# A change to a kernel

A Trainium2 kernel in Tile. Each change is traced through the code before it is run; then its result is given, and at the end why.

## The inputs

The reference program's inputs, by name, type and shape:

~~~text
x: float32 [2, 1024, 256]
ctx_1024: float32 [2, 64, 256]
mask_BxSxS2_bk1: bool [2, 1024, 64]
L0_attn_w_q: float32 [16, 256, 64]
L0_attn_w_k: float32 [16, 256, 64]
L0_attn_w_v: float32 [16, 256, 64]
L0_attn_w_o: float32 [1024, 256]
L0_xattn_W_kv: float32 [256, 512]
L0_xattn_b_kv: float32 [512]
L0_xattn_W_q: float32 [256, 256]
L0_xattn_b_q: float32 [256]
L0_xattn_W1: float32 [256, 1024]
L0_xattn_b1: float32 [1024]
L0_xattn_W2: float32 [1024, 256]
L0_xattn_b2: float32 [256]
L0_ffn_Wr: float32 [256, 8]
L0_ffn_br: float32 [8]
L0_ffn_W1: float32 [8, 256, 1024]
L0_ffn_b1: float32 [8, 1024]
L0_ffn_W2: float32 [8, 1024, 256]
L0_ffn_b2: float32 [8, 256]
L1_attn_W_qkv: float32 [256, 768]
L1_attn_b_qkv: float32 [768]
L1_attn_W_proj: float32 [256, 256]
L1_attn_b_proj: float32 [256]
L1_xattn_wq: float32 [256, 256]
L1_xattn_wk: float32 [256, 256]
L1_xattn_wv: float32 [256, 256]
L1_xattn_wo: float32 [256, 256]
L1_ffn_clip_x: float32 [1]
L1_ffn_clip_down: float32 [1]
L1_ffn_w_gate: float32 [704, 256]
L1_ffn_w_up: float32 [704, 256]
L1_ffn_w_down: float32 [256, 704]
~~~

## The kernel

This version passes the check below. Parts that the changes do not touch are left out, as marked.

~~~python
from contextlib import ExitStack
import concourse.bass as bass
import concourse.tile as tile
from concourse import mybir, bass_isa
from concourse.masks import make_identity
from concourse._compat import with_exitstack
F32 = mybir.dt.float32
BF16 = mybir.dt.bfloat16
U8 = mybir.dt.uint8
AF = mybir.ActivationFunctionType
ALU = mybir.AluOpType
AX = mybir.AxisListType
P = 128
B, S, D = 2, 1024, 256
T = B * S
NG = 4
GT = T // NG
SK = 64
E = 8
EPS = 1e-5
QMAX = 127.0
MAGIC = 12582912.0
R_XK, R_XQ, R_XB1, R_MB1, R_LQ, R_LK = 0, 2, 4, 12, 76, 80
class Decoder:
    def __init__(self, ctx, tc, t):
        self.ctx, self.tc, self.nc, self.t = ctx, tc, tc.nc, t
        self.n_evac = 0
        pool = lambda name, bufs, **kw: ctx.enter_context(tc.tile_pool(name=name, bufs=bufs, **kw))
        self.const = pool("const", 1)
        self.wp = pool("weights", 4)
        self.xp = pool("x", 6)
        self.rp = pool("r", 4)
        self.sm = pool("small", 4)
        self.ps_s = pool("ps_s", 2, space=bass.MemoryType.PSUM)
        self.ps_t = pool("ps_t", 3, space=bass.MemoryType.PSUM)
        self.ps_a = pool("ps_a", 1, space=bass.MemoryType.PSUM)
    def wide(self):
        return self.ps_s.tile([P, 2, 512], F32, tag="s", name="wide")
    def bank(self):
        return self.ps_t.tile([P, 512], F32, tag="t", name="bank")
    def acc(self):
        return self.ps_a.tile([P, 512], F32, tag="a", name="acc")
    def evac(self, out, in_, scale=None):
        nc = self.nc
        self.n_evac += 1
        if self.n_evac % 2:
            if scale is None:
                nc.vector.tensor_copy(out, in_)
            else:
                nc.vector.tensor_scalar(out, in_, scale, None, ALU.mult)
        elif scale is None:
            nc.scalar.copy(out, in_)
        else:
            nc.scalar.activation(out, in_, AF.Copy, scale=scale)
    def weight(self, src, parts, cols):
        w = self.wp.tile([P, 2048], F32, tag="w", name="w")
        v = w[:, : parts * cols].rearrange("p (a c) -> p a c", a=parts)
        if src is not None:
            self.nc.sync.dma_start(v, src)
        return v
    def setup(self):
        nc, t, const = self.nc, self.t, self.const
        self.ident = const.tile([P, P], F32, name="ident")
        make_identity(nc, self.ident)
        self.identb = const.tile([P, P], BF16, name="identb")
        nc.vector.tensor_copy(self.identb, self.ident)
        self.nhalf = const.tile([P, 4], F32, name="nhalf")
        nc.gpsimd.memset(self.nhalf, -0.5)
        self.x = []
        for g in range(NG):
            xg = self.xp.tile([P, 4, D], F32, tag="x", name="xg")
            b, h = divmod(g, 2)
            nc.sync.dma_start(
                xg, t["x"][b, h * GT : (h + 1) * GT, :].rearrange("(i p) d -> p i d", p=P)
            )
            self.x.append(xg)
        rows = const.tile([P, P], F32, name="rows")
        nc.gpsimd.memset(rows, 0.0)
        q = nc.scalar
        q.dma_start(rows[R_XK : R_XK + 2, :], t["L0_xattn_b_kv"][0:D].rearrange("(r c) -> r c", c=P))
        q.dma_start(rows[R_XQ : R_XQ + 2, :], t["L0_xattn_b_q"].rearrange("(r c) -> r c", c=P))
        q.dma_start(rows[R_XB1 : R_XB1 + 8, :], t["L0_xattn_b1"].rearrange("(r c) -> r c", c=P))
        q.dma_start(rows[R_MB1 : R_MB1 + 64, :], t["L0_ffn_b1"].rearrange("e (r c) -> (e r) c", c=P))
        for r, lo in ((R_LQ, 0), (R_LK, D)):
            q.dma_start(
                rows[r : r + 4, :].rearrange("g (j i) -> g j i", i=32)[:, :, 0:16],
                t["L1_attn_b_qkv"][lo : lo + D].rearrange("(g j i) -> g j i", g=4, i=16),
            )
        ps = self.bank()
        nc.tensor.transpose(ps[:, 0:P], rows, self.ident)
        self.cols = const.tile([P, P], F32, name="cols")
        nc.vector.tensor_copy(self.cols, ps[:, 0:P])
        def row(name, src, n):
            r = const.tile([P, n], F32, name=name)
            q.dma_start(r, src.partition_broadcast(P))
            return r
        self.xbv = row("xbv", t["L0_xattn_b_kv"][D : 2 * D], D)
        self.xb2 = row("xb2", t["L0_xattn_b2"], D)
        self.br = row("br", t["L0_ffn_br"], E)
        self.lbv = row("lbv", t["L1_attn_b_qkv"][2 * D : 3 * D], D)
        self.lbp = row("lbp", t["L1_attn_b_proj"], D)
        self.clip = const.tile([P, 2], F32, name="clip")
        q.dma_start(self.clip[:, 0:1], t["L1_ffn_clip_x"].partition_broadcast(P))
        q.dma_start(self.clip[:, 1:2], t["L1_ffn_clip_down"].partition_broadcast(P))
        self.mb2 = const.tile([E, D], F32, name="mb2")
        q.dma_start(self.mb2, t["L0_ffn_b2"])
        ctxn = const.tile([P, D], F32, name="ctxn")
        q.dma_start(ctxn, t["ctx_1024"].rearrange("b s d -> (b s) d"))
        ps = self.bank()
        for c in range(2):
            nc.tensor.transpose(ps[:, c * P : (c + 1) * P], ctxn[:, c * P : (c + 1) * P], self.ident)
        self.ctxT = const.tile([P, 2, P], F32, name="ctxT")
        nc.vector.tensor_copy(self.ctxT.rearrange("p a c -> p (a c)"), ps[:, 0 : 2 * P])
    def transposed(self, xg):
        nc = self.nc
        xT = self.xp.tile([P, 2, GT], F32, tag="xT", name="xT")
        for c in range(2):
            ps = self.bank()
            for i in range(4):
                nc.tensor.transpose(
                    ps[:, i * P : (i + 1) * P], xg[:, i, c * P : (c + 1) * P], self.ident
                )
            self.evac(xT[:, c, :], ps)
        return xT
    def layernorm(self, r):
        nc = self.nc
        mv = self.sm.tile([P, 4, 2], F32, tag="mv", name="mv")
        for i in range(4):
            st = self.sm.tile([P, 6], F32, tag="st", name="st")
            nc.vector.bn_stats(st, r[:, i, :])
            nc.vector.bn_aggr(mv[:, i, :], st)
        ve = self.sm.tile([P, 4], F32, tag="ve", name="ve")
        nc.vector.tensor_scalar(ve, mv[:, :, 1], EPS, None, ALU.add)
        rstd = self.sm.tile([P, 4], F32, tag="rstd", name="rstd")
        nc.gpsimd.tensor_tensor(rstd, ve, self.nhalf, ALU.pow)
        x = self.xp.tile([P, 4, D], F32, tag="x", name="xg")
        for i in range(4):
            nc.vector.tensor_scalar(
                x[:, i, :], r[:, i, :], mv[:, i, 0:1], rstd[:, i : i + 1], ALU.subtract, ALU.mult
            )
        return x
    def attention(self, b, pools, G, hp, wq, wk, wv, xT, scale, bq=None, bk=None, bv=None):
        nc = self.nc
        st = P // hp
        ptp, pp, qkp, vp, aop = pools
        aoT = aop.tile([P, G, S], F32, tag="aoT", name="aoT")
        units = []
        for g in range(G):
            for qb in range(4):
                for j in range(0, hp, 2):
                    units.append((g, qb, j))
        made = {}
        def project(g):
            cols = slice(g * P, (g + 1) * P)
            out = []
            for w, bias, by in ((wq, bq, scale), (wk, bk, None)):
                d = qkp.tile([P, S], F32, tag="qk", name="qk")
                ps = self.wide()
                for blk in range(2):
                    for c in range(2):
                        nc.tensor.matmul(
                            ps[:, blk, :], lhsT=w[:, c, cols], rhs=xT[2 * b + blk][:, c, :],
                            start=c == 0, stop=c == 1,
                        )
                flat = ps.rearrange("p a c -> p (a c)")
                if bias is None:
                    self.evac(d, flat, by)
                else:
                    nc.vector.tensor_scalar(
                        d, flat, self.cols[:, bias + g : bias + g + 1], by or 1.0, ALU.add, ALU.mult
                    )
                out.append(d)
            v = vp.tile([P, 8, P], F32, tag="v", name="v")
            ps = self.wide().rearrange("p a (k c) -> p (a k) c", c=P)
            for kt in range(8):
                for c in range(2):
                    nc.tensor.matmul(
                        ps[:, kt, :],
                        lhsT=xT[2 * b + kt // 4][:, c, (kt % 4) * P : (kt % 4 + 1) * P],
                        rhs=wv[:, c, cols], start=c == 0, stop=c == 1,
                    )
            if bv is None:
                self.evac(v, ps)
            else:
                nc.vector.tensor_tensor(
                    v, ps, bv[:, cols].unsqueeze(1).to_broadcast([P, 8, P]), ALU.add
                )
            return (*out, v)
        def softmax(unit, qt):
            g, qb, j = unit
            qT, kT, _ = made[g]
            q0 = qb * 256 + qt * P
            sc = [self.wide(), self.wide()]
            for kb in range(2):
                for h in range(2):
                    rows = slice((j + h) * st, (j + h + 1) * st)
                    nc.tensor.matmul(
                        sc[h][:, kb, :], lhsT=qT[rows, q0 : q0 + P],
                        rhs=kT[rows, kb * 512 : (kb + 1) * 512], start=True, stop=True,
                    )
            out = []
            for h in range(2):
                nm = self.sm.tile([P, 1], F32, tag="nm", name="nm")
                nc.vector.tensor_reduce(nm, sc[h], AX.XY, ALU.max, negate=True)
                p = pp.tile([P, S], F32, tag="p", name="p")
                sum_ = self.sm.tile([P, 1], F32, tag="sum", name="sum")
                nc.scalar.activation(
                    p, sc[h].rearrange("p a c -> p (a c)"), AF.Exp, bias=nm, accum_out=sum_
                )
                rs = self.sm.tile([P, 1], F32, tag="rs", name="rs")
# ... lines 211 to 213 left out
            return out
        def turn(p, pT, qt):
            for half in range(2):
                ps = self.bank()
                for k in range(4):
                    kt = half * 4 + k
                    nc.tensor.transpose(
                        ps[:, k * P : (k + 1) * P], p[:, kt * P : (kt + 1) * P], self.ident
                    )
                self.evac(
                    pT[:, half * 4 : half * 4 + 4, qt * P : (qt + 1) * P],
                    ps.rearrange("p (k q) -> p k q", q=P),
                )
        state = {}
        def finish(unit, qt, probs):
            g, qb, j = unit
            if qt == 0:
                state["pT"] = [ptp.tile([P, 8, 256], F32, tag="pT", name="pT") for _ in range(2)]
# ... lines 232 to 247 left out
        steps = [(u, qt) for u in units for qt in range(2)]
        made[0] = project(0)
        last = None
        for n, (u, qt) in enumerate(steps):
# ... lines 252 to 258 left out
        return aoT
    def projected(self, aT, wo, nchunk, i0):
        ps = self.acc().rearrange("p (i d) -> p i d", i=2)
        for i in range(2):
            for c in range(nchunk):
                self.nc.tensor.matmul(
                    ps[:, i, :], lhsT=aT[:, c, (i0 + i) * P : (i0 + i + 1) * P], rhs=wo[:, c, :],
                    start=c == 0, stop=c == nchunk - 1,
                )
        return ps
    def after_attention(self, b, aoT, wo, G, residual):
        for h in range(2):
            g = 2 * b + h
            r = self.rp.tile([P, 4, D], F32, tag="r", name="r")
            for i in range(0, 4, 2):
                ps = self.projected(aoT, wo, G, h * 4 + i)
                residual(g, i, r[:, i : i + 2, :], ps)
            self.x[g] = self.layernorm(r)
    def attention_pools(self, s):
        return [
            s.enter_context(self.tc.tile_pool(name=n, bufs=k))
            for n, k in (("pT", 3), ("p", 3), ("qk", 4), ("v", 2), ("aoT", 1))
        ]
    def l0_attn(self):
        nc, t = self.nc, self.t
        xT = [self.transposed(x) for x in self.x]
# ... lines 285 to 293 left out
        wo = self.weight(t["L0_attn_w_o"].rearrange("(g p) d -> p g d", p=P), 8, D)
        def residual(g, i, r, ps):
            nc.vector.scalar_tensor_tensor(
                r.rearrange("p i d -> p (i d)"),
                self.x[g][:, i : i + 2, :].rearrange("p i d -> p (i d)"), 2.0,
                ps.rearrange("p i d -> p (i d)"), ALU.mult, ALU.add,
            )
        nxT = [None] * NG
# ... lines 302 to 308 left out
        self.xT = nxT
    def l0_xattn(self):
# ... lines 311 to 315 left out
        with ExitStack() as s:
            one = s.enter_context(self.tc.tile_pool(name="xa1", bufs=1))
            two = s.enter_context(self.tc.tile_pool(name="xa2", bufs=2))
            kT = one.tile([P, 2, P], F32, name="xkT")
            v = one.tile([SK, B, D], F32, name="xv")
# ... lines 321 to 344 left out
            for g in range(NG):
                b = g // 2
                xT = self.xT[g]
                xb = self.rp.tile([P, 4, D], F32, tag="r", name="r")
# ... lines 349 to 351 left out
                qT = two.tile([P, 2, GT], F32, name="xqT")
# ... lines 353 to 371 left out
                nm = self.sm.tile([P, 4], F32, tag="nm4", name="nm4")
                nc.vector.tensor_reduce(nm, sc, AX.X, ALU.max, negate=True)
                p = two.tile(wide4, F32, name="xp")
                nc.vector.tensor_tensor(p, sc, nm.unsqueeze(2).to_broadcast(wide4), ALU.add)
                nc.scalar.activation(p, p, AF.Exp)
                sum_ = self.sm.tile([P, 4], F32, tag="sum4", name="sum4")
                nc.vector.tensor_reduce(sum_, p, AX.X, ALU.add)
                rs = self.sm.tile([P, 4], F32, tag="rs4", name="rs4")
# ... lines 380 to 384 left out
                pT = two.tile([SK, GT], F32, name="xpT")
# ... lines 386 to 391 left out
                oT = two.tile([P, 2, GT], F32, name="xoT")
                self.evac(oT, ps)
                hT = two.tile([P, 8, GT], F32, name="xhT")
# ... lines 395 to 407 left out
                for i in range(0, 4, 2):
                    ps = self.projected(hT, w2, 8, i)
                    nc.vector.tensor_tensor(xb[:, i : i + 2, :], ps, xb[:, i : i + 2, :], ALU.add)
                self.x[g] = self.layernorm(xb)
                nxT.append(self.transposed(self.x[g]))
            self.xT = nxT
    def entmax(self, pool):
        nc, t = self.nc, self.t
        NT = T // P
        full = [P, NT, E]
        wr = pool.tile([P, 2, E], F32, name="wr")
        nc.sync.dma_start(wr, t["L0_ffn_Wr"].rearrange("(c p) e -> p c e", p=P))
        ps = self.acc()[:, 0 : NT * E].rearrange("p (n e) -> p n e", e=E)
        for n in range(NT):
            for c in range(2):
                nc.tensor.matmul(
                    ps[:, n, :], lhsT=self.xT[n // 4][:, c, (n % 4) * P : (n % 4 + 1) * P],
                    rhs=wr[:, c, :], start=c == 0, stop=c == 1,
                )
        xs = pool.tile(full, F32, name="xs")
        nc.vector.tensor_tensor(xs, ps, self.br.unsqueeze(1).to_broadcast(full), ALU.add)
        nc.vector.tensor_scalar(xs, xs, 0.5, None, ALU.mult)
        small = lambda name: pool.tile([P, NT], F32, name=name)
        mx, lo, dm, tau, f_lo, sum_, pr = map(small, ("mx", "lo", "dm", "tau", "flo", "esum", "pr"))
        u = pool.tile(full, F32, name="u")
        p = pool.tile(full, F32, name="gates")
        def power(at):
            nc.vector.tensor_tensor(u, xs, at.unsqueeze(2).to_broadcast(full), ALU.subtract)
            nc.vector.scalar_tensor_tensor(p, u, 0.0, u, ALU.max, ALU.mult)
            nc.vector.tensor_reduce(sum_, p, AX.X, ALU.add)
        nc.vector.tensor_reduce(mx, xs, AX.X, ALU.max)
        nc.vector.tensor_scalar(lo, mx, -1.0, None, ALU.add)
        nc.vector.tensor_scalar(dm, mx, -((1.0 / E) ** 0.5), None, ALU.add)
        nc.vector.tensor_tensor(dm, dm, lo, ALU.subtract)
        power(lo)
        nc.vector.tensor_scalar(f_lo, sum_, -1.0, None, ALU.add)
        for _ in range(25):
            nc.vector.tensor_scalar(dm, dm, 0.5, None, ALU.mult)
            nc.vector.tensor_tensor(tau, lo, dm, ALU.add)
            power(tau)
            nc.vector.scalar_tensor_tensor(pr, sum_, -1.0, f_lo, ALU.add, ALU.mult)
            nc.vector.scalar_tensor_tensor(pr, pr, 0.0, dm, ALU.is_ge, ALU.mult)
            nc.vector.tensor_tensor(lo, lo, pr, ALU.add)
        nc.vector.reciprocal(sum_, sum_)
        nc.vector.tensor_tensor(u, p, sum_.unsqueeze(2).to_broadcast(full), ALU.mult)
        nc.vector.scalar_tensor_tensor(p, u, 1e-9, u, ALU.is_gt, ALU.mult)
        return p
    def l0_ffn(self):
        nc, t = self.nc, self.t
        with ExitStack() as s:
            one = s.enter_context(self.tc.tile_pool(name="moe1", bufs=1))
            two = s.enter_context(self.tc.tile_pool(name="moe2", bufs=3))
            gates = self.entmax(one)
            accs = []
            def begin():
                gT = one.tile([E, T], F32, name="gT")
                for h in range(4):
                    ps = self.bank()
                    for i in range(4):
                        nc.tensor.transpose(
                            ps[0:E, i * P : (i + 1) * P], gates[:, h * 4 + i, :], self.ident
                        )
                    self.evac(gT[:, h * GT : (h + 1) * GT], ps[0:E, :])
                for g in range(NG):
                    a = self.rp.tile([P, 4, D], F32, tag="r", name="r")
                    for i in range(0, 4, 2):
                        ps = self.acc().rearrange("p (i d) -> p i d", i=2)
                        for k in range(2):
                            n = g * 4 + i + k
                            nc.tensor.matmul(
                                ps[:, k, :], lhsT=gT[:, n * P : (n + 1) * P], rhs=self.mb2,
                                start=True, stop=True,
                            )
                        nc.vector.tensor_tensor(
                            a[:, i : i + 2, :], ps, self.x[g][:, i : i + 2, :], ALU.add
                        )
                    accs.append(a)
            def hidden(e, g, w1):
                hT = two.tile([P, 8, GT], F32, name="mhT")
                for f in range(0, 8, 2):
                    ps = self.wide()
                    for k in range(2):
                        for c in range(2):
                            nc.tensor.matmul(
                                ps[:, k, :], lhsT=w1[:, c, (f + k) * P : (f + k + 1) * P],
                                rhs=self.xT[g][:, c, :], start=c == 0, stop=c == 1,
                            )
                    for k in range(2):
                        col = R_MB1 + e * 8 + f + k
                        bias = self.cols[:, col : col + 1]
                        if f == 0 and k == 0:
                            nc.vector.tensor_scalar(
                                hT[:, f + k, :], ps[:, k, :], bias, 0.0, ALU.add, ALU.max
                            )
                        else:
                            nc.scalar.activation(hT[:, f + k, :], ps[:, k, :], AF.Relu, bias=bias)
                return hT
            def gather(e, g, hT, w2):
                if not accs:
                    begin()
                for i in range(0, 4, 2):
                    ps = self.projected(hT, w2, 8, i)
                    for k in range(2):
                        a = accs[g][:, i + k, :]
                        nc.vector.scalar_tensor_tensor(
                            a, ps[:, k, :], gates[:, g * 4 + i + k, e : e + 1], a, ALU.mult, ALU.add
                        )
            last = None
            for e in range(E):
                w1 = self.weight(t["L0_ffn_W1"][e].rearrange("(c p) f -> p c f", p=P), 2, 4 * D)
                w2 = self.weight(t["L0_ffn_W2"][e].rearrange("(f p) d -> p f d", p=P), 8, D)
                for g in range(NG):
                    hT = hidden(e, g, w1)
                    if last is not None:
                        gather(*last)
                    last = (e, g, hT, w2)
            gather(*last)
            for g in range(NG):
                self.x[g] = self.layernorm(accs[g])
            self.xT = [self.transposed(x) for x in self.x]
    def l1_attn(self):
        nc, t = self.nc, self.t
        wqkv = self.weight(t["L1_attn_W_qkv"].rearrange("(c p) o -> p c o", p=P), 2, 3 * D)
        with ExitStack() as s:
            one = s.enter_context(self.tc.tile_pool(name="la1", bufs=1))
            pools = self.attention_pools(s)
            w = []
            for k in range(3):
                v = self.weight(None, 2, 512)
                nc.gpsimd.memset(v, 0.0)
                nc.gpsimd.tensor_copy(
                    v.rearrange("p c (h i) -> p c h i", i=32)[:, :, :, 0:16],
                    wqkv[:, :, k * D : (k + 1) * D].rearrange("p c (h i) -> p c h i", i=16),
                )
                w.append(v)
            bv = one.tile([P, 512], F32, name="lbvp")
            nc.gpsimd.memset(bv, 0.0)
            nc.gpsimd.tensor_copy(
                bv.rearrange("p (h i) -> p h i", i=32)[:, :, 0:16],
                self.lbv.rearrange("p (h i) -> p h i", i=16),
            )
            wo = one.tile([P, 4, D], F32, name="lwo")
            nc.gpsimd.memset(wo, 0.0)
            for j in range(4):
                nc.sync.dma_start(
                    wo[32 * j : 32 * j + 16, :, :],
                    t["L1_attn_W_proj"].rearrange("(g j i) d -> j i g d", g=4, j=4)[j],
                )
            def residual(g, i, r, ps):
                nc.gpsimd.tensor_tensor(
                    r, self.x[g][:, i : i + 2, :],
                    self.lbp.unsqueeze(1).to_broadcast([P, 2, D]), ALU.add,
                )
                nc.vector.tensor_tensor(r, ps, r, ALU.add)
            nxT = [None] * NG
            for b in range(B):
                aoT = self.attention(b, pools, 4, 4, *w, self.xT, 0.25, R_LQ, R_LK, bv)
                self.after_attention(b, aoT, wo, 4, residual)
                for g in (2 * b, 2 * b + 1):
                    nxT[g] = self.transposed(self.x[g])
            self.xT = nxT
    def l1_xattn(self):
        nc, t = self.nc, self.t
        H = 16
        with ExitStack() as s:
            one = s.enter_context(self.tc.tile_pool(name="lx1", bufs=1))
            two = s.enter_context(self.tc.tile_pool(name="lx2", bufs=2))
            mask = one.tile([P, T // P, SK], U8, name="mask")
            nc.sync.dma_start(
                mask, t["mask_BxSxS2_bk1"].rearrange("b (n p) k -> p (b n) k", p=P)
            )
            keep = one.tile([P, T // P, SK], U8, name="keep")
            nc.vector.tensor_scalar(keep, mask, 0.0, None, ALU.is_equal)
            wT = []
            for name in ("wq", "wk", "wv", "wo"):
                w = two.tile([P, 2, D], F32, name="lxw")
                nc.sync.dma_start(w, t["L1_xattn_" + name].rearrange("(o p) d -> p o d", p=P))
                ps = self.bank()
                for d in range(2):
                    for o in range(2):
                        k = 2 * d + o
                        nc.tensor.transpose(
                            ps[:, k * P : (k + 1) * P], w[:, o, d * P : (d + 1) * P], self.ident
                        )
                v = one.tile([P, 2, D], F32, name=f"lx{name}T")
                self.evac(v.rearrange("p a c -> p (a c)"), ps)
                wT.append(v)
            wqT, wkT, wvT, woT = wT
            ofhead = one.tile([P, 8], F32, name="ofhead")
            nc.vector.tensor_reduce(
                ofhead, self.ident.rearrange("p (h i) -> p h i", i=16), AX.X, ALU.add
            )
            ps = self.bank()
            for m in range(2):
                for c in range(2):
# ... lines 603 to 606 left out
            kT = one.tile([P, 2, P], F32, name="lxkT")
            self.evac(kT.rearrange("p a c -> p (a c)"), ps[:, 0 : 2 * P])
            kblk = one.tile([P, B, 2, 8, SK], F32, name="kblk")
            blk = [P, 8, SK]
            for b in range(B):
                for m in range(2):
                    nc.vector.tensor_tensor(
                        kblk[:, b, m],
                        kT[:, m, b * SK : (b + 1) * SK].unsqueeze(1).to_broadcast(blk),
                        ofhead.unsqueeze(2).to_broadcast(blk), ALU.mult,
                    )
            twice = one.tile([P, 2, B, 2, SK], F32, name="twice")
            for k in range(2):
                nc.vector.tensor_copy(
                    twice[:, :, :, k, :], self.ctxT.rearrange("p c (b k) -> p c b k", b=B)
                )
            ps = self.bank()
            for b in range(B):
                for c in range(2):
# ... lines 626 to 630 left out
            vblk = one.tile([P, B, H, 16], F32, name="vblk")
            nc.gpsimd.memset(vblk, 0.0)
            for k in range(2):
                rows = slice(k * SK, (k + 1) * SK)
                for b in range(B):
                    nc.vector.tensor_copy(
                        vblk[rows, b].rearrange("p (m k) i -> p m k i", k=2)[:, :, k, :],
                        ps[rows, b * D : (b + 1) * D].rearrange("p (m k i) -> p m k i", k=2, i=16)[:, :, k, :],
                    )
            wide = [P, H, SK]
            for g in range(NG):
                b = g // 2
                xT = self.xT[g]
                qT = two.tile([P, 2, GT], F32, name="lxqT")
                ps = self.wide()
                for m in range(2):
                    for c in range(2):
                        nc.tensor.matmul(
                            ps[:, m, :], lhsT=wqT[:, c, m * P : (m + 1) * P], rhs=xT[:, c, :],
                            start=c == 0, stop=c == 1,
                        )
                self.evac(qT, ps, 0.25)
                pT = two.tile([P, 8, GT], F32, name="lxpT")
                for i in range(4):
                    p = two.tile(wide, F32, name="lxp", bufs=3)
                    nc.gpsimd.memset(p, -1e10)
                    ps = self.wide()
                    for m in range(2):
                        nc.tensor.matmul(
                            ps[:, m, :], lhsT=qT[:, m, i * P : (i + 1) * P],
                            rhs=kblk[:, b, m].rearrange("p h k -> p (h k)"), start=True, stop=True,
                        )
                    nc.vector.copy_predicated(
                        p, keep[:, g * 4 + i, :].unsqueeze(1).to_broadcast(wide),
                        ps.rearrange("p m (h k) -> p (m h) k", k=SK),
                    )
                    nm = self.sm.tile([P, H], F32, tag="nmh", name="nmh")
                    nc.vector.tensor_reduce(nm, p, AX.X, ALU.max, negate=True)
                    nc.vector.tensor_tensor(p, p, nm.unsqueeze(2).to_broadcast(wide), ALU.add)
                    nc.scalar.activation(p, p, AF.Exp)
                    sum_ = self.sm.tile([P, H], F32, tag="sumh", name="sumh")
                    nc.vector.tensor_reduce(sum_, p, AX.X, ALU.add)
                    rs = self.sm.tile([P, H], F32, tag="rsh", name="rsh")
                    nc.vector.reciprocal(rs, sum_)
                    nc.gpsimd.tensor_tensor(p, p, rs.unsqueeze(2).to_broadcast(wide), ALU.mult)
                    for half in range(2):
                        tp = self.bank()
                        for k in range(4):
                            m = half * 4 + k
                            nc.tensor.transpose(
                                tp[:, k * P : (k + 1) * P],
                                p[:, 2 * m : 2 * m + 2, :].rearrange("p h k -> p (h k)"), self.ident,
                            )
                        self.evac(
                            pT[:, half * 4 : half * 4 + 4, i * P : (i + 1) * P],
                            tp.rearrange("p (k q) -> p k q", q=P),
                        )
                aoT = two.tile([P, 2, GT], F32, name="lxaoT")
# ... lines 689 to 698 left out
                r = self.rp.tile([P, 4, D], F32, tag="r", name="r")
# ... lines 700 to 705 left out
    def rounded(self, out, v, by, tail):
        nc = self.nc
        nc.vector.tensor_scalar(v, v, by, QMAX, ALU.mult, ALU.min)
        nc.vector.tensor_scalar(v, v, -QMAX - 1.0, MAGIC, ALU.max, ALU.add)
        tail.tensor_scalar(out, v, -MAGIC, 1.0, ALU.add, ALU.mult)
    def l1_ffn(self, out):
        nc, t = self.nc, self.t
        I = 704
        NI = 6
        last = I - 5 * P
        with ExitStack() as s:
            one = s.enter_context(self.tc.tile_pool(name="lf1", bufs=1))
            prep = s.enter_context(ExitStack())
            two = prep.enter_context(self.tc.tile_pool(name="lf2", bufs=2))
            sig = one.tile([P, 2], F32, name="sig")
            nc.scalar.activation(sig, self.clip, AF.Sigmoid)
            def scales(w, n):
                sc = one.tile([P, 2, n], F32, name=f"sc{len(made)}")
                nc.vector.tensor_reduce(sc[:, 0, :], w, AX.X, ALU.max, apply_absolute_value=True)
                nc.vector.tensor_scalar(sc[:, 0, :], sc[:, 0, :], 1.0 / QMAX, None, ALU.mult)
                nc.vector.reciprocal(sc[:, 1, :], sc[:, 0, :])
                return sc[:, 0, :], sc[:, 1, :]
            made = []
            for name in ("w_gate", "w_up"):
                w = two.tile([P, NI, D], F32, name="fw")
# ... lines 731 to 735 left out
                wq = two.tile([P, NI, D], BF16, name="fwq")
                for c in range(NI):
                    self.rounded(wq[:, c, :], w[:, c, :], rc[:, c : c + 1], nc.vector)
                wT = one.tile([P, 2, NI * P], BF16, name=f"{name}T")
                for d in range(2):
                    ps = self.ps_t.tile([P, 1024], BF16, tag="t", name="bankb")
# ... lines 742 to 748 left out
            w = two.tile([P, 2, I], F32, name="fwd")
            nc.sync.dma_start(w, t["L1_ffn_w_down"].rearrange("(c p) i -> p c i", p=P))
            sd, rc = scales(w, 2)
            wq = two.tile([P, 2, I], BF16, name="fwdq")
            for c in range(2):
                self.rounded(wq[:, c, :], w[:, c, :], rc[:, c : c + 1], nc.vector)
            wdT = one.tile([P, NI, D], BF16, name="wdT")
            for c in range(NI):
                n = P if c < NI - 1 else last
                ps = self.ps_t.tile([P, 1024], BF16, tag="t", name="bankb")
# ... lines 759 to 763 left out
            ones = one.tile([P, P], F32, name="ones")
            nc.gpsimd.memset(ones, 1.0)
            ps = self.bank()
            for d in range(2):
                dg = two.tile([P, P], F32, name="dg")
# ... lines 769 to 772 left out
            srow = one.tile([P, D], F32, name="srow")
            self.evac(srow, ps[:, 0:D])
            prep.close()
            def whole_scale(parts, k, name):
                sc = one.tile([P, 4], F32, name=name)
                nc.vector.tensor_reduce(sc[:, 0:1], parts, AX.X, ALU.max)
                nc.gpsimd.partition_all_reduce(sc[:, 1:2], sc[:, 0:1], P, bass_isa.ReduceOp.max)
                nc.vector.tensor_scalar(
                    sc[:, 2:3], sc[:, 1:2], sig[:, k : k + 1], 1.0 / QMAX, ALU.mult, ALU.mult
                )
                nc.vector.reciprocal(sc[:, 3:4], sc[:, 2:3])
                return sc[:, 2:3], sc[:, 3:4]
            xm = one.tile([P, NG], F32, name="xm")
# ... lines 786 to 792 left out
            big = s.enter_context(self.tc.tile_pool(name="lf3", bufs=1))
            two = s.enter_context(self.tc.tile_pool(name="lf4", bufs=2))
            h = big.tile([P, NI, T], F32, name="h")
            hm = one.tile([P, NI * NG], F32, name="hm")
            nc.gpsimd.memset(hm, 0.0)
            for g in range(NG):
                v = two.tile([P, 4, D], F32, name="xv")
                nc.vector.tensor_scalar(v, self.x[g], rx, QMAX, ALU.mult, ALU.min)
                nc.vector.tensor_scalar(v, v, -QMAX - 1.0, MAGIC, ALU.max, ALU.add)
                xq = two.tile([P, 4, D], BF16, name="xq")
                nc.gpsimd.tensor_scalar(xq, v, -MAGIC, 1.0, ALU.add, ALU.mult)
                xqT = two.tile([P, 2, GT], BF16, name="xqT")
                for c in range(2):
                    ps = self.ps_t.tile([P, 1024], BF16, tag="t", name="bankb")
# ... lines 807 to 811 left out
                for c in range(NI):
# ... lines 813 to 820 left out
                    sl = two.tile([P, GT], F32, name="sl")
# ... lines 822 to 834 left out
            for g in range(NG):
                hq = two.tile([P, NI, GT], BF16, name="hq")
# ... lines 837 to 841 left out
                r = self.rp.tile([P, 4, D], F32, tag="r", name="r")
# ... lines 843 to 857 left out
    def store(self, out, g, x):
        b, h = divmod(g, 2)
        self.nc.sync.dma_start(
            out[b, h * GT : (h + 1) * GT, :].rearrange("(i p) d -> p i d", p=P), x
        )
@with_exitstack
def kernel_body(ctx: ExitStack, tc: tile.TileContext, t, out):
    d = Decoder(ctx, tc, t)
    d.setup()
    d.l0_attn()
    d.l0_xattn()
    d.l0_ffn()
    d.l1_attn()
    d.l1_xattn()
    d.l1_ffn(out)
_INS = [
# ... lines 874 to 882 left out
def kernel(**inputs):
# ... lines 884 to 888 left out
    for name in _INS:
        a = np.ascontiguousarray(inputs[name])
        arrays[f"in_{name}"] = a
        t[name] = nc.dram_tensor(
            f"in_{name}", a.shape, mybir.dt.from_np(a.dtype), kind="ExternalInput"
        ).ap()
    out = nc.dram_tensor("out_0", (B, S, D), F32, kind="ExternalOutput").ap()
# ... lines 896 to 900 left out
~~~

## The check

Each version is built for the chip and then run in the instruction-level simulator with its race detector on. The run must end, and the outputs must be finite and agree with the reference within bounds. A version can fail by a data race, a semaphore race, a deadlock, NaN or inf, wrong values, a read of memory that it has not written, or a refusal by the build. The simulator fills memory that was never written with NaN and refuses most reads of bytes that still belong to an earlier tile. Tile gives a tile its slot at its first write; tiles of one tag take their slots in the order in which the code first writes them, while other ready work may be reordered; a deadlock over slots is found when the kernel is built.

## Change 1, to the kernel above

~~~diff
--- before.py
+++ after.py
@@ -7,6 +7,7 @@
 F32 = mybir.dt.float32
 BF16 = mybir.dt.bfloat16
 U8 = mybir.dt.uint8
+F32R = mybir.dt.float32r
 AF = mybir.ActivationFunctionType
 ALU = mybir.AluOpType
 AX = mybir.AxisListType
@@ -20,7 +21,7 @@
 EPS = 1e-5
 QMAX = 127.0
 MAGIC = 12582912.0
-R_XK, R_XQ, R_XB1, R_MB1, R_LQ, R_LK = 0, 2, 4, 12, 76, 80
+R_XK, R_XQ, R_XB1, R_MB1, R_LQ, R_LK = 0, 2, 4, 12, 76, 78
 class Decoder:
     def __init__(self, ctx, tc, t):
         self.ctx, self.tc, self.nc, self.t = ctx, tc, tc.nc, t
@@ -83,8 +84,7 @@
         q.dma_start(rows[R_MB1 : R_MB1 + 64, :], t["L0_ffn_b1"].rearrange("e (r c) -> (e r) c", c=P))
         for r, lo in ((R_LQ, 0), (R_LK, D)):
             q.dma_start(
-                rows[r : r + 4, :].rearrange("g (j i) -> g j i", i=32)[:, :, 0:16],
-                t["L1_attn_b_qkv"][lo : lo + D].rearrange("(g j i) -> g j i", g=4, i=16),
+                rows[r : r + 2, :], t["L1_attn_b_qkv"][lo : lo + D].rearrange("(r c) -> r c", c=P)
             )
         ps = self.bank()
         nc.tensor.transpose(ps[:, 0:P], rows, self.ident)
@@ -527,44 +527,222 @@
             self.xT = [self.transposed(x) for x in self.x]
     def l1_attn(self):
         nc, t = self.nc, self.t
-        wqkv = self.weight(t["L1_attn_W_qkv"].rearrange("(c p) o -> p c o", p=P), 2, 3 * D)
+        w = self.weight(t["L1_attn_W_qkv"].rearrange("(c p) o -> p c o", p=P), 2, 3 * D)
+        wo = self.weight(t["L1_attn_W_proj"].rearrange("(c p) o -> p c o", p=P), 2, D)
         with ExitStack() as s:
-            one = s.enter_context(self.tc.tile_pool(name="la1", bufs=1))
-            pools = self.attention_pools(s)
-            w = []
-            for k in range(3):
-                v = self.weight(None, 2, 512)
-                nc.gpsimd.memset(v, 0.0)
-                nc.gpsimd.tensor_copy(
-                    v.rearrange("p c (h i) -> p c h i", i=32)[:, :, :, 0:16],
-                    wqkv[:, :, k * D : (k + 1) * D].rearrange("p c (h i) -> p c h i", i=16),
-                )
-                w.append(v)
-            bv = one.tile([P, 512], F32, name="lbvp")
-            nc.gpsimd.memset(bv, 0.0)
-            nc.gpsimd.tensor_copy(
-                bv.rearrange("p (h i) -> p h i", i=32)[:, :, 0:16],
-                self.lbv.rearrange("p (h i) -> p h i", i=16),
+            pool = lambda n, k: s.enter_context(self.tc.tile_pool(name=n, bufs=k))
+            one, qkp, stp, ptp, rawp = pool("la1", 1), pool("qk", 1), pool("st", 2), pool("pT", 8), pool("raw", 2)
+            eye = one.tile([P, 32], F32, name="eye32")
+            nc.vector.tensor_reduce(
+                eye, self.ident.rearrange("p (j c) -> p c j", c=32), AX.X, ALU.add
             )
-            wo = one.tile([P, 4, D], F32, name="lwo")
-            nc.gpsimd.memset(wo, 0.0)
-            for j in range(4):
-                nc.sync.dma_start(
-                    wo[32 * j : 32 * j + 16, :, :],
-                    t["L1_attn_W_proj"].rearrange("(g j i) d -> j i g d", g=4, j=4)[j],
-                )
-            def residual(g, i, r, ps):
-                nc.gpsimd.tensor_tensor(
-                    r, self.x[g][:, i : i + 2, :],
-                    self.lbp.unsqueeze(1).to_broadcast([P, 2, D]), ALU.add,
-                )
-                nc.vector.tensor_tensor(r, ps, r, ALU.add)
+            sel = {}
+            for name, at in (("qh", (0, 2)), ("ql", (1, 3)), ("kh", (0, 1)), ("kl", (2, 3))):
+                f = one.tile([P, P], F32, name=f"sel_{name}")
+                nc.gpsimd.memset(f, 0.0)
+                for k in at:
+                    nc.gpsimd.tensor_copy(
+                        f.rearrange("p (a k i) -> p a k i", a=2, k=4)[:, :, k, :],
+                        eye.rearrange("p (a i) -> p a i", a=2),
+                    )
+                sel[name] = one.tile([P, P], F32R, name=f"selr_{name}")
+                nc.vector.tensor_copy(sel[name], f)
+            ones = one.tile([P, P], F32R, name="onesr")
+            f = one.tile([P, P], F32, name="onesf")
+            nc.gpsimd.memset(f, 1.0)
+            nc.vector.tensor_copy(ones, f)
+            cz = []
+            for k in range(2):
+                z = one.tile([P, 4, 2, 64], F32, name=f"cz{k}")
+                nc.gpsimd.memset(z, 0.0)
+                cz.append(z)
+            def project(b, m):
+                parts = {}
+                for name, lo, bias in (("q", 0, R_LQ), ("k", D, R_LK)):
+                    ps = self.wide()
+                    for blk in range(2):
+                        for c in range(2):
+                            nc.tensor.matmul(
+                                ps[:, blk, :], lhsT=w[:, c, lo + m * P : lo + (m + 1) * P],
+                                rhs=self.xT[2 * b + blk][:, c, :], start=c == 0, stop=c == 1,
+                            )
+                    flat = ps.rearrange("p a c -> p (a c)")
+                    col = self.cols[:, bias + m : bias + m + 1]
+                    hi = qkp.tile([P, S], F32R, name=f"{name}h")
+                    nc.scalar.activation(hi, flat, AF.Identity, bias=col)
+                    rest = qkp.tile([P, S], F32R, name=f"{name}l")
+                    nc.vector.scalar_tensor_tensor(
+                        rest, flat, col, hi.bitcast(F32), ALU.add, ALU.subtract
+                    )
+                    parts[name + "h"], parts[name + "l"] = hi, rest
+                return parts
+            def values(b):
+                v = qkp.tile([P, 8, 288], F32, name="v")
+                nc.gpsimd.memset(v, 1.0)
+                heads = v[:, :, 0:272].rearrange("p k (h i) -> p k h i", i=17)
+                for k in range(0, 8, 4):
+                    ps = self.wide()
+                    for kt in range(k, k + 4):
+                        o = ps.rearrange("p a (i c) -> p (a i) c", c=D)[:, kt - k, :]
+                        for c in range(2):
+                            nc.tensor.matmul(
+                                o, lhsT=self.xT[2 * b + kt // 4][:, c, (kt % 4) * P : (kt % 4 + 1) * P],
+                                rhs=w[:, c, 2 * D : 3 * D], start=c == 0, stop=c == 1,
+                            )
+                    for kt in range(k, k + 4):
+                        o = ps.rearrange("p a (i c) -> p (a i) c", c=D)[:, kt - k, :]
+                        nc.vector.tensor_tensor(
+                            heads[:, kt, :, 0:16], o.rearrange("p (h i) -> p h i", i=16),
+                            self.lbv.rearrange("p (h i) -> p h i", i=16), ALU.add,
+                        )
+                return v
+            def stacks(parts, jp):
+                j = jp % 4
+                rows = slice(32 * j, 32 * j + 32)
+                out = []
+                for name in ("q", "k"):
+                    ps = self.wide()
+                    for blk in range(2):
+                        for k, half in enumerate("hl"):
+                            nc.tensor.matmul(
+                                ps[:, blk, :], lhsT=sel[name + half][rows, :],
+                                rhs=parts[name + half][rows, blk * 512 : (blk + 1) * 512],
+                                start=k == 0, stop=k == 1,
+                            )
+                    st = stp.tile([P, S], F32R, tag=name, name=f"{name}st")
+                    self.evac(st, ps.rearrange("p a c -> p (a c)"))
+                    out.append(st)
+                return out
+            state = {}
+            def maxima(qk, qb, qt):
+                qst, kst = qk
+                if qt == 0:
+                    state["nm"] = self.sm.tile([P, 4, 2], F32, tag="nm8", name="nm8")
+                q0 = qb * 512 + qt * P
+                sc = [self.wide(), self.wide()]
+                for kb in range(2):
+                    for a in range(2):
+                        rows = slice(64 * a, 64 * a + 64)
+                        nc.tensor.matmul(
+                            sc[a][:, kb, :], lhsT=qst[rows, q0 : q0 + P],
+                            rhs=kst[rows, kb * 512 : (kb + 1) * 512], start=True, stop=True,
+                        )
+                for a in range(2):
+                    nc.vector.tensor_reduce(
+                        state["nm"][:, qt, a : a + 1], sc[a], AX.XY, ALU.max, negate=True
+                    )
+            def shifts(n):
+                nm, z = state["nm"], cz[n % 2]
+                hi = self.sm.tile([P, 4, 2], F32R, tag="nmh", name="nmh")
+                nc.vector.tensor_copy(hi, nm)
+                nc.vector.tensor_copy(z[:, :, :, 0], hi.bitcast(F32))
+                nc.vector.tensor_tensor(z[:, :, :, 1], nm, hi.bitcast(F32), ALU.subtract)
+                ps = self.bank()
+                for qt in range(4):
+                    nc.tensor.transpose(
+                        ps[:, qt * P : (qt + 1) * P], z[:, qt].rearrange("p a c -> p (a c)"), self.ident
+                    )
+                c = stp.tile([P, 512], F32R, tag="c", name="c")
+                self.evac(c, ps)
+                return c
+            def weights(qk, qb, c, kt, pT):
+                qst, kst = qk
+                ps = [self.bank(), self.bank()]
+                for a in range(2):
+                    rows = slice(64 * a, 64 * a + 64)
+                    nc.tensor.matmul(
+                        ps[a], lhsT=kst[rows, kt * P : (kt + 1) * P],
+                        rhs=qst[rows, qb * 512 : (qb + 1) * 512], start=True, stop=False,
+                    )
+                for a in range(2):
+                    rows = slice(64 * a, 64 * a + 64)
+                    nc.tensor.matmul(ps[a], lhsT=ones[rows, :], rhs=c[rows, :], start=False, stop=True)
+                for a in range(2):
+                    nc.scalar.activation(pT[a], ps[a], AF.Exp, scale=0.25)
+            def mix(v, jp, kt, pT, av):
+                for a in range(2):
+                    h = 2 * jp + a
+                    o = 32 * (h % 4)
+                    nc.tensor.matmul(
+                        av[o : o + 32, :], lhsT=v[:, kt, 17 * h : 17 * h + 32], rhs=pT[a],
+                        start=kt == 0, stop=kt == 7, tile_position=(0, o),
+                    )
+            def quotient(av, a_tok, quad):
+                raw = rawp.tile([P, 512], F32, tag="raw", name="raw")
+                self.evac(raw, av)
+                ps = self.bank().rearrange("p (t h i) -> p t h i", t=4, h=4)
+                for qt in range(4):
+                    nc.tensor.transpose(
+                        ps[:, qt].rearrange("p h i -> p (h i)"), raw[:, qt * P : (qt + 1) * P], self.ident
+                    )
+                rz = self.sm.tile([P, 4, 4], F32, tag="rz", name="rz")
+                nc.vector.reciprocal(rz, ps[:, :, :, 16])
+                nc.vector.tensor_tensor(
+                    a_tok[:, :, quad, :].rearrange("p t (h i) -> p t h i", i=16), ps[:, :, :, 0:16],
+                    rz.unsqueeze(3).to_broadcast([P, 4, 4, 16]), ALU.mult,
+                )
             nxT = [None] * NG
+            def output(b, qb, a_tok):
+                g = 2 * b + qb
+                aT = rawp.tile([P, 2, GT], F32, tag="aT", name="aT")
+                for c in range(2):
+                    ps = self.bank()
+                    for i in range(4):
+                        nc.tensor.transpose(
+                            ps[:, i * P : (i + 1) * P],
+                            a_tok[:, i, 2 * c : 2 * c + 2, :].rearrange("p a i -> p (a i)"), self.ident,
+                        )
+                    self.evac(aT[:, c, :], ps)
+                r = self.rp.tile([P, 4, D], F32, tag="r", name="r")
+                for i in range(0, 4, 2):
+                    ps = self.projected(aT, wo, 2, i)
+                    rv = r[:, i : i + 2, :]
+                    nc.gpsimd.tensor_tensor(
+                        rv, self.x[g][:, i : i + 2, :], self.lbp.unsqueeze(1).to_broadcast([P, 2, D]), ALU.add
+                    )
+                    nc.vector.tensor_tensor(rv, ps, rv, ALU.add)
+                self.x[g] = self.layernorm(r)
+                nxT[g] = self.transposed(self.x[g])
             for b in range(B):
-                aoT = self.attention(b, pools, 4, 4, *w, self.xT, 0.25, R_LQ, R_LK, bv)
-                self.after_attention(b, aoT, wo, 4, residual)
-                for g in (2 * b, 2 * b + 1):
-                    nxT[g] = self.transposed(self.x[g])
+                parts, v = project(b, 0), values(b)
+                a_tok = [rawp.tile([P, 4, 4, 64], F32, tag="a_tok", name="a_tok") for _ in range(2)]
+                av = [None, None]
+                steps = [(jp, qb) for jp in range(8) for qb in range(2)]
+                qk = {0: stacks(parts, 0)}
+                chunks = [(jp, qb, qt) for jp, qb in steps for qt in range(4)]
+                at = 0
+                def ahead(upto):
+                    nonlocal at, parts
+                    while at < min(upto, len(chunks)):
+                        jp, qb, qt = chunks[at]
+                        if jp not in qk:
+                            if jp == 4:
+                                parts = project(b, 1)
+                            qk[jp] = stacks(parts, jp)
+                        maxima(qk[jp], qb, qt)
+                        at += 1
+                        if qt == 3:
+                            made[jp, qb] = shifts(at // 4)
+                made = {}
+                ahead(6)
+                late = []
+                for n, (jp, qb) in enumerate(steps):
+                    if jp % 2 == 0:
+                        av[qb] = self.acc()
+                    for kt in range(8):
+                        pT = [ptp.tile([P, 512], F32, tag="pT", name="pT") for _ in range(2)]
+                        weights(qk[jp], qb, made[jp, qb], kt, pT)
+                        if kt % 2 == 0:
+                            ahead(4 * n + 7 + kt // 2)
+                        late.append((v, jp, kt, pT, av[qb]))
+                        if len(late) > 2:
+                            mix(*late.pop(0))
+                    while late:
+                        mix(*late.pop(0))
+                    if jp % 2 == 1:
+                        quotient(av[qb], a_tok[qb], jp // 2)
+                for qb in range(2):
+                    output(b, qb, a_tok[qb])
             self.xT = nxT
     def l1_xattn(self):
         nc, t = self.nc, self.t
~~~

### Trace

1. The diff, in order.
 - `F32R` is a new dtype name.
 - `R_LK` goes from 80 to 78. The L1 q and k biases now fill two dense rows each (76-77, 78-79) of `rows`.
 - `l1_attn`: `wqkv` becomes `w`, and `wo` becomes a [P, 2, 256] view under tag "w".
 - Pools la1, qk (1), st (2), pT (8), raw (2) replace the attention pools.
 - New constants: `eye`, four `sel` matrices, `ones`, and the two `cz` tiles.
 - New helpers: `project`, `values`, `stacks`, `maxima`, `shifts`, `weights`, `mix`, `quotient`, `output`. PSUM comes from `wide()` (2 slots of 2 banks), `bank()` (3 slots) and `acc()` (1 slot).
 - The main loop runs 16 steps (jp, qb) per batch, with `ahead` running maxima early and `late` delaying mixes.

2. Bias rows. `rows[r : r + 2, :]` takes 256 values as 2 x 128, so q is in rows 76-77 and k in 78-79. `col = self.cols[:, bias + m : bias + m + 1]` with m = 0, 1 reads columns 76-79. Row 75 is the last one of `R_MB1`, since 12 + 64 = 76. There is no overlap, and `memset(rows, 0.0)` fills the remainder.

3. Selection. `eye` sums `ident` over j, so eye[p, c] = 1 where p % 32 = c. Each `f` is zeroed, then two of the four k slots receive `eye` viewed as (a, i). The q slots hold h, l, h, l; the k slots hold h, h, l, l. The products over 64 rows are hh, lh, hl, ll, the full product per head. For jp = 3 the rows are 96:128, K = 32 for both operands, and both are F32R. `project(b, 0)` writes all four parts before `stacks` reads them. Writing F32R through Scalar and Vector gives 4-byte elements in SBUF. Operands match.

4. Is any part of `v` unwritten? `memset(v, 1.0)` covers all 288 columns, and `heads` overwrites 16 of each 17. The widest slice in `mix` is h = 15: 255:287, inside 288. Column 17h+16 stays 1 and gives the sum at output row 16, which `ps[:, :, :, 16]` reads. All 32 rows of each quadrant are written, so `raw` is fully defined.

5. Shifts. `cz` is zeroed once, and columns 0 and 1 of each 64 are rewritten. The transpose puts head a's hi and lo at partitions 64a and 64a+1. `ones[rows, :]` sums them into every key row, so the exponent is 0.25(score - max). The maximum is taken over unscaled scores, which agrees with `scale=0.25`. `nm8` is complete when qt == 3 calls `shifts`. The start and stop flags pair up: scores use start=True and the shift adds with start=False into the same bank.

6. Lookahead slots. `ahead(6)` does chunks 0-5, with `made[0,0]` at chunk 3. At n = 0, kt = 2 the bound is 8, so `made[0,1]` exists before n = 1. Chunk 8 is reached at n = 0, kt = 4 and opens `stacks` for jp = 1, the second of 2 slots. Chunk 16 (jp = 2) is reached at n = 2, kt = 4, after the last `weights` of jp = 0 at n = 1. The `c` tile of (1,0) is made at n = 1, kt = 2, when (0,0)'s is finished. Chunk 32 calls `project(b, 1)` into the single-slot parts, all of whose readers, jp 0-3, are already issued. These rotations close.

7. SBUF. Per partition: qk 16 KiB + v 9 KiB; st 16 + 4; pT 16; raw 4 + 8 + 8; la1 about 9.1. The sum is about 90 KiB. L0 attention with G = 8 already takes 24 + 12 + 16 + 8 + 32 = 92 KiB from the same remainder. The growth in the persistent pools is a few small tiles only, so space is not the concern. The "w" tag holds two live views of 4 slots.

8. `acc()` lifetimes. The pool is `self.ps_a = pool("ps_a", 1, ...)`, and every `acc()` tile has tag "a". `steps` runs (0,0), (0,1), (1,0), (1,1), and so on. The loop has `if jp % 2 == 0: av[qb] = self.acc()` and `if jp % 2 == 1: quotient(av[qb], ...)`.
 - n = 0, (0,0): av[0] is A0, first written by `mix` at h = 0, kt = 0. Quadrants 0 and 1 are filled.
 - n = 1, (0,1): av[1] is A1, first written by `mix` at kt = 0.
 - n = 2, (1,0): `mix` writes A0 again, heads 2 and 3, quadrants 64:96 and 96:128. `quotient` then reads A0 through `self.evac(raw, av)`.
 - n = 3, (1,1): likewise for A1.
 A0 therefore lives from n = 0 to the end of n = 2, while A1 needs a slot at n = 1. There is one slot.

9. Could reordering rescue this by running all of (1,0) before A1's first write? That needs the pT tiles of (1,0). The pT tag has 8 slots, and each kt takes two, so (0,1) first-writes 16 pT tiles and (1,0)'s come after them in tag order. Tiles of (0,1) at kt = 0-3 fill all 8 slots. The kt = 4 pair needs the kt = 0 pair released. The only reader of those is `mix(v, 0, 0, pT, av[1])`, which must write A1. A1 waits for A0's release, A0's release waits for `evac(raw, av)` at n = 2, that waits for the mixes of (1,0), and those wait for pT tiles behind (0,1)'s. The chain is a closed cycle, whatever ready work moves.

10. Could PSUM hold a second accumulator? Slots are 2 x 2 banks (ps_s), 3 (ps_t) and 1 (ps_a), 8 banks in all, matching the 8 banks per partition that the Trainium skill's PSUM page gives. The diff does not touch the pool counts. A1 can come only from ps_a, so nothing opens the cycle.

11. Remaining places. `a_tok` has 2 tiles per batch and 2 slots; batch 0's are consumed by `output` before batch 1's first quotient. `output` writes `aT` fully before `projected` reads it. `mix` column positions o = 0, 32, 64, 96 equal the output's start partitions, as the skill's TensorE page requires. `tensor_tensor` in `shifts` reads SBUF only; in `quotient` it reads one PSUM tensor. No refusal shows in these operands.

12. Weighing. The slot cycle of steps 8-9 holds on every schedule and arises in batch 0 at the second step, so the forecast is that the build finds a deadlock over the single ps_a slot before any value is computed. A refusal of some F32R operand is the lesser alternative; no printed line shows one.

Verdict before the run: it deadlocks (chance of passing: 3 in 100).

### Result

The version deadlocked.

~~~text
DeadlockException: Deadlock detected!
Tile v_14140 (needed by I-14141, InstMemset from kernel.py::581) is waiting for a slot of tag 'v' (without tag= or offset=, a tile's tag is its name) of pool 'qk' (bufs=1); all of that tag's slots are held by v_11508.
Tile acc_11768 (needed by I-11826, InstMatmult from kernel.py::666) is waiting for a slot of tag 'a' of pool 'ps_a' (bufs=1); all of that tag's slots are held by acc_11613.
Tile pT_11840 (needed by I-11848, InstActivation from kernel.py::661) is waiting for a slot of tag 'pT' (without tag= or offset=, a tile's tag is its name) of pool 'pT' (bufs=8); all of that tag's slots are held by pT_11769, pT_11770, pT_11787, pT_11788, pT_11797, pT_11798, pT_11828, pT_11829.
Tile bank_11864 (needed by I-11866, InstMatmult from kernel.py::653) is waiting for a slot of tag 't' of pool 'ps_t' (bufs=3); all of that tag's slots are held by bank_11842, bank_11843, bank_11863.
Tile qst_11995 (needed by I-11996, InstTensorCopy from kernel.py::49) is waiting for a slot of tag 'q' of pool 'st' (bufs=2); all of that tag's slots are held by qst_11543, qst_11700.
Tile kst_12002 (needed by I-12003, InstTensorCopy from kernel.py::53) is waiting for a slot of tag 'k' of pool 'st' (bufs=2); all of that tag's slots are held by kst_11550, kst_11707.
If the tiles on a line above must be live at the same time, raise bufs= for their tag or give some of them another tag.
  line 1074, in kernel: with tile.TileContext(nc) as tc:
~~~

## Trying a fix

Steps 8 and 9 found this fault: in the message, acc_11768 is A1, wanted by the matmul at line 666, acc_11613 is A0, which holds ps_a's only slot, and the eight pT tiles held are those step 9 counts. The other waits queue behind that cycle.

~~~diff
--- before.py
+++ after.py
@@ -708,5 +708,5 @@
                 a_tok = [rawp.tile([P, 4, 4, 64], F32, tag="a_tok", name="a_tok") for _ in range(2)]
                 av = [None, None]
-                steps = [(jp, qb) for jp in range(8) for qb in range(2)]
+                steps = [(2 * m + a, qb) for m in range(4) for qb in range(2) for a in range(2)]
                 qk = {0: stacks(parts, 0)}
                 chunks = [(jp, qb, qt) for jp, qb in steps for qt in range(4)]
~~~

Both jp of a pair now run before qb changes, so quotient reads each accumulator before the next is written. New risk: chunk 16 asks for a third stack at n = 2, kt = 4, while weights of jp = 0 still has kt = 5-7 to issue. Those need no later tile, so the stack's evacuation can wait. Space is unchanged. Values never yet computed are the main doubt. Chance of passing: 80 in 100.

The patched version passed the check.

The run confirms that ordering alone opens the cycle, and that two stack slots per tag suffice in this order; the patched version was not run on a chip. The patch cures the fault. It gives up the alternation of `qb` inside a pair, and with `bufs=2` the `stacks` tiles of jp = 2, reached at n = 2, kt = 4, must wait until the last `weights` of jp = 0 in that step. No printed line shows another place to mend.

## Why change 1 failed

A tile keeps its slot until its last reader, so the accumulators live at once may not exceed the `bufs` of their tag. That rule comes from the message and the code. Before the change, the printed uses of `acc()` were safe on one slot: in `projected` with its callers, in `entmax` and in `begin`, each tile is filled and read before the next opens.

On a chip. The build stops while the instructions are being ordered, so no program exists and nothing reaches a chip.

On a chip. The build stops while the instructions are being ordered, so no program exists and nothing reaches a chip.

The trace in hindsight. The forecast was right. Steps 8 and 9 decided it, and both hold. Recounted in the order of the failing version: chunk 16 needs 4n + 7 + kt/2 = 17, so n = 2, kt = 4; chunk 32 gives n = 6, kt = 4; the highest `v` slice is 255:287; the new pools total about 90 KiB; PSUM holds 4 + 3 + 1 banks. Step 7's G = 8 for the first attention rests on left-out lines, though the printed `w_o` load of 8 parts supports it. The result agrees with step 9 that reordering ready work could not open the cycle. Step 12's lesser doubt about F32R operands is answered by the patched version, which keeps them and passed.

To carry over. When a change keeps an accumulator open over several trips of an interleaved loop, list for each accumulator its first write and last read in step order, and compare the number live with the `bufs` of its tag. Then check whether a full operand pool, such as pT here, prevents the later step from running first.
